# A change to a kernel

A Trainium2 kernel in raw Bass. Each change is traced through the code before it is run; then its result is given, and at the end why.

## The inputs

From the reference program:

~~~python
kernel_name = 'mk_pixart_seq_d1_seqx_r2_222b25'
~~~

The reference program's inputs, by name, type and shape:

~~~text
x: float32 [16, 256, 512]
cond_1024: float32 [16, 512]
ctx_1024: float32 [16, 256, 512]
L0_xcond_ln1_w: float32 [1024, 512]
L0_xcond_ln1_b: float32 [1024]
L0_xcond_ln2_w: float32 [1024, 512]
L0_xcond_ln2_b: float32 [1024]
L0_xcond_ln3_w: float32 [1024, 512]
L0_xcond_ln3_b: float32 [1024]
L0_xcond_qkv_w: float32 [1536, 512]
L0_xcond_sa_out_w: float32 [512, 512]
L0_xcond_q_w: float32 [512, 512]
L0_xcond_k_w: float32 [512, 512]
L0_xcond_v_w: float32 [512, 512]
L0_xcond_ca_out_w: float32 [512, 512]
L0_xcond_ffn_w1: float32 [2048, 512]
L0_xcond_ffn_b1: float32 [2048]
L0_xcond_ffn_w2: float32 [512, 2048]
L0_xcond_ffn_b2: float32 [512]
~~~

## The kernel

This version passes the check below. Parts that the changes do not touch are left out, as marked.

~~~python
from contextlib import ExitStack
import concourse.bass as bass
import numpy as np
from concourse import mybir
F32 = mybir.dt.float32
F32R = mybir.dt.float32r
ACT = mybir.ActivationFunctionType
ALU = mybir.AluOpType
AX = mybir.AxisListType
P = 128
EPS = 1e-5
ROPE_BASE = 10000.0
MATS = "qkvo"
KC = 4
T = 2
LAG = 8
def stage_order(B):
    N = 2 * B
    places = {}
    def put(place, *step):
        places.setdefault(place, []).append(step)
    def weight_rows(place, rows, gap):
        for n, row in enumerate(rows):
            if n < 4:
                put(place, "w_load", *row)
        for n, row in enumerate(rows):
            put(place + gap * (n + 1), "w_split", *row)
            if n + 4 < len(rows):
                put(place + gap * (n + 1), "w_load", *rows[n + 4])
    def layer_rows(layer, m):
        return [(layer, m, c) for c in range(KC)]
    def spread(first, count, units):
        last = {}
        for n, unit in enumerate(units):
            place = first + n * count // len(units)
            put(place, *unit)
            last[unit[:4]] = place
        return last
    def project(m, i, t):
        return [("project", m, i, t, c) for c in range(KC)]
    def turns(last):
        for step, place in last.items():
            put(place + 6, "rope_turn", *step[1:])
            put(place + 8, "rope_low", *step[1:])
            put(place + 8, "spill", *step[1:])
    def shares(*stretches):
        last = {}
        for first, count, units in stretches:
            last.update(spread(first, count, units))
        return last
# ... lines 51 to 97 left out
    for G in range(2 * N):
        for half in range(2):
# ... lines 100 to 119 left out
    for before, after in zip(rows["k"], rows["q"]):
# ... lines 121 to 124 left out
    for half in range(2):
        yield ("turn_x", 0, half)
    for half in range(2):
        yield ("x_high", 0, half)
        yield ("x_low", 0, half)
    for before, after in zip(rows["q"], rows["v"]):
# ... lines 131 to 134 left out
    for before, after in zip(rows["v"], rows["o"]):
# ... lines 136 to 154 left out
    HEADS = 16 * N
# ... lines 156 to 168 left out
def block_kernel(nc, x, condT, ctxT, lnT, lnb, attnT, w1T, b1, w2T, b2, cos, sin, pick, ident_in, x1, x2, out):
    B, L, D = x.shape
    HALF = cos.shape[2]
    HD = 2 * HALF
    H = D // HD
    F = b1.shape[1] * P
    HG = H // 2
    FC = F // P
    ROWS = 3 * HD
    OH = 4
    MROWS = ROWS + 2 * OH
    N_ITEMS = 2 * B
    EARLY = 3 * KC
    order = list(stage_order(B))
    kinds = {}
    nth = {}
    for step in order:
        kinds[step[0]] = kinds.get(step[0], 0) + 1
        nth[step] = kinds[step[0]]
    products, raw_turn = {}, {}
    for step in order:
# ... lines 190 to 201 left out
    NW = 4
    slot_loads, turn = [0] * NW, 0
    for step in order:
# ... lines 205 to 214 left out
    for step in order:
        if step in raw_turn:
# ... lines 217 to 222 left out
    for step in order:
        if step[0] in ("rope_turn", "turn_x"):
# ... lines 225 to 228 left out
    NB = 4
    score_users = [step for step in order if step[0] in ("scores", "weigh", "max_turn")]
    score_turn = {step: n for n, step in enumerate(score_users)}
    NS = 3
    with ExitStack() as whole:
        turned = {m: nc.dram_tensor(f"{m}_turned", (2, D, 2, L), F32, kind="Internal").ap() for m in "qk"}
        def sem(name):
            return whole.enter_context(nc.semaphore(name))
        def keep(name, shape, dt=F32):
            return whole.enter_context(nc.sbuf_tensor(name, shape, dt))
        ident = keep("ident", [P, P])
        gb = keep("gb", [P, 3, 2 * KC, B])
        neg_half = keep("neg_half", [P, 4])
# ... lines 242 to 244 left out
        b1_sb = keep("b1_sb", [P, F // P])
        x_out, b1_in = sem("x_out"), sem("b1_in")
        def hidden_row(k):
            c = k // 2
            if k % 2 == 0:
                return w1T[:, c * P:(c + 1) * P].rearrange("(k p) f -> p k f", p=P)
            return w2T[c * P:(c + 1) * P, :]
        def hidden_view(k, raw):
            return raw.rearrange("p (k f) -> p k f", k=KC) if k % 2 == 0 else raw
        w_split = sem("w_split")
        with ExitStack() as stage:
            def sb(name, shape, dt=F32):
                return stage.enter_context(nc.sbuf_tensor(name, shape, dt))
            w_raw = sb("w_raw", [P, NW, D])
            ln_b = sb("ln_b", [P, 3, 2 * KC])
            cond_sb = sb("cond_sb", [P, KC, B])
            cos_sb = sb("cos_sb", [P, T, 2, HALF])
            pick_sb = sb("pick_sb", [P, OH])
            sin_sb = sb("sin_sb", [P, T, 2, 2, HALF])
            xn = sb("xn", [P, T, D])
            stats = sb("stats", [P, T, 6])
            mv = sb("mv", [P, T, 2])
            rstd_in = sb("rstd_in", [P, T])
            rstd = sb("rstd", [P, T])
            xT = sb("xT", [P, KC, L])
            (x_hi, ctx_hi), (x_lo, ctx_lo) = ([both[:, n, :, :] for n in range(2)] for both in (xx_hi, xx_lo))
            rope_c = [sb(f"rope_c{n}", [P, D]) for n in range(2)]
            rope_s = sb("rope_s", [P, D])
            NT = 2
            rot_hi, rot_lo = (sb(f"rot_{part}", [P, NT, KC, P], F32R) for part in ("hi", "lo"))
            NG = 3
            qT = sb("qT", [MROWS, NG, HG, L], F32R)
            kT = sb("kT", [MROWS, NG, HG, L], F32R)
            NV = 3
            v_sb = [sb(f"v_sb{n}", [P, T, D]) for n in range(NV)]
            neg_max = [sb(f"neg_max{n}", [P, T, HG]) for n in range(2)]
            max_parts = sb("max_parts", [P, 2, T, 2, OH])
            maxT = [sb(f"maxT{n}", [2 * OH, L], F32R) for n in range(2)]
            NP = 6
            prob = sb("prob", [P, NP, T, L])
            sums_sb = sb("sums_sb", [P, NP, L])
            ones = sb("ones", [P, HD])
            den_inv = sb("den_inv", [P, L])
            o_sb = sb("o_sb", [P, L])
            o_hi = sb("o_hi", [P, KC, L], F32R)
            o_lo = sb("o_lo", [P, KC, L], F32R)
            def psum(name, n):
                return stage.enter_context(nc.psum_tensor(name, [P, n, 512], F32))
            ps_s = psum("ps_s", NS)
            ps_g = psum("ps_g", NB)
            ps_o = psum("ps_o", 1)
            first_mods = [prob.rearrange("p n t l -> p (n t l)")[:, c * 2 * D:(c + 1) * 2 * D] for c in range(KC - 1)]
            first_mods.append(sums_sb.rearrange("p n l -> p (n l)")[:, 0:2 * D])
            first_in = [sem(f"first_mod_in{c}") for c in range(KC)]
            small_in = {name: sem(f"{name}_in") for name in ("cond", "lnb", "ident", "pick", "cos", "sin")}
            x_in, res_in, ctx_in = (sem(n) for n in ("x_in", "res_in", "ctx_in"))
            max_in = [sem(f"max_in{n}") for n in range(2)]
            raw_in = [sem(f"raw_in{n}") for n in range(NW)]
            spilled = {m: [sem(f"spilled_{m}{t}") for t in range(T)] for m in "qk"}
            stack_in = {m: [sem(f"stack_{m}{n}") for n in range(2)] for m in "qk"}
            STACKS = {"q": 2, "k": 3}
            mod_done, x_turned, product_done, rope_turned, scores_done, max_turned, weigh_done, mix_done, rows_used = (
                sem(n) for n in ("mod_done", "x_turned", "product_done", "rope_turned", "scores_done",
                                 "max_turned", "weigh_done", "mix_done", "rows_used"))
            w_hi_done, x_full, x_hi_done, ctx_hi_done, rot_hi_done, v_done, maxes_copied, exp_done, log_done, den_inverted, o_hi_done = (
                sem(n) for n in ("w_hi_done", "x_full", "x_hi_done", "ctx_hi_done", "rot_hi_done", "v_done",
                                 "maxes_copied", "exp_done", "log_done", "den_inverted", "o_hi_done"))
            constants_set, picked, mod_added, gb_ready, norm_stats, norm_means, norm_var, x_normed, x_low_done, ctx_low_done = (
                sem(n) for n in ("constants_set", "picked", "mod_added", "gb_ready", "norm_stats", "norm_means", "norm_var",
                                 "x_normed", "x_low_done", "ctx_low_done"))
            cos_done, rope_taken, rot_lo_done, max_done, max_hi_done, max_split, o_divided, o_lo_done, res_added = (
                sem(n) for n in ("cos_done", "rope_taken", "rot_lo_done", "max_done", "max_hi_done",
                                 "max_split", "o_divided", "o_lo_done", "res_added"))
            rstd_done, rope_added, ones_set, halves_added = (sem(n) for n in ("rstd_done", "rope_added", "ones_set", "halves_added"))
            def bank(step):
                return bank_turn[step] % NB
            def bank_left(step):
                n = bank_turn[step] - NB
                if n < 0:
                    return None
                old = bank_users[n]
                if old[0] == "project":
                    m, i, t = old[1:4]
                    if m == "v":
                        return v_done, values[i, t]
                    if m == "o":
                        return res_added, sums[i, t]
                    return rope_taken, ropes[m, i, t]
                if old[0] == "rope_turn":
                    return rot_lo_done, nth[old]
                if old[0] == "turn_x":
                    return x_full, nth[old]
                return mod_added, old[1] + 1
            def score_bank(step):
                return score_turn[step] % NS
            def scores_left(step):
                n = score_turn[step] - NS
                if n < 0:
                    return None
                old = score_users[n]
                return {"scores": max_done, "weigh": exp_done, "max_turn": maxes_copied}[old[0]], nth[old]
            def sides(m, i):
                if m == "o":
                    return o_hi, o_lo
                if i < B and i % 2 == 0 or B <= i < N_ITEMS and m in "kv" or i == N_ITEMS + 1:
                    return ctx_hi, ctx_lo
                return x_hi, x_lo
            def x_users(i):
                before = i - 2 if i < B or i > N_ITEMS else i - 1
                readers = "qkv" if before < B else "q" if i <= N_ITEMS else "kv"
                return max(products[m, before, t] for m in readers for t in range(T))
            def raw_left(step):
                for old in raw_before[step]:
                    if old[0] == "w_load":
                        yield w_split, nth["w_split", *old[1:]]
                    else:
                        yield mod_done, nth["mod", *old[1:]]
            def x_ready(m, i, c):
                if m == "o":
                    return o_lo_done, KC * i + c + 1
                half = c // 2
                if m in "kv" and i >= B:
                    return ctx_low_done, 2 * (i - B) + half + 1
                return x_low_done, nth["x_low", i, half]
            def last_use(m, layer, c):
                return nth["project", m, layer * B + B - 1, 1, c]
            def rot_free(n):
                m, i, t = list(ropes)[n - 1 - NT]
                return spilled[m][t], 32 * (i + 1)
            def attention_tensor(eng):
                for step in order:
# ... lines 376 to 382 left out
                    if kind == "mod":
# ... lines 384 to 394 left out
                        for m in range(2 * KC):
                            ins = eng.matmul(ps_g[:, b, m * B:(m + 1) * B], row[:, m * P:(m + 1) * P], cond_sb[:, c, :],
                                             start=c == 0 and m == 0, stop=c == KC - 1, skip_group_check=True)
                        ins.then_inc(mod_done, 1)
                    elif kind == "turn_x":
                        i, half = step[1:]
                        if i == 0 and half == 0:
                            eng.wait_ge(small_in["ident"], 16)
                        eng.wait_ge(x_normed, T * (i + 1))
                        for c in range(2):
                            for t in range(T):
                                k = 2 * half + c
                                ins = eng.transpose(ps_g[:, bank(step), c * L + t * P:c * L + (t + 1) * P],
                                                    xn[:, t, k * P:(k + 1) * P], ident[:, :])
                        ins.then_inc(x_turned, 1)
                    elif kind == "project":
                        m, i, t, c = step[1:]
# ... lines 412 to 414 left out
                        eng.wait_ge(*x_ready(m, i, c))
                        eng.wait_ge(w_split, nth["w_split", layer, m, c])
                        hi, lo = sides(m, i)
                        for j, (a, w) in enumerate(((hi, w_hi), (hi, w_lo), (lo, w_hi))):
                            ins = eng.matmul(ps_g[:, b, :], a[:, c, t * P:(t + 1) * P], w[:, row, :],
                                             start=c == 0 and j == 0, stop=c == KC - 1 and j == 2)
                        ins.then_inc(product_done if c == KC - 1 else rows_used, 1)
                    elif kind == "rope_turn":
                        m, i, t = step[1:]
                        eng.wait_ge(rope_added, ropes[m, i, t])
                        turned = rope_c[ropes[m, i, t] % 2]
                        for c in range(KC):
                            ins = eng.transpose(ps_g[:, bank(step), c * P:(c + 1) * P], turned[:, c * P:(c + 1) * P], ident[:, :])
                        ins.then_inc(rope_turned, 1)
                    elif kind == "scores":
                        n = step[1]
                        G, j = divmod(n, HG)
                        if j == 0:
                            for m in "kq":
                                eng.wait_ge(stack_in[m][G % 2], 16 * STACKS[m] * (G // 2 + 1))
                        for t in range(T):
                            ins = eng.matmul(ps_s[:, score_bank(step), t * L:(t + 1) * L], qT[0:ROWS, G % NG, j, t * P:(t + 1) * P],
                                             kT[0:ROWS, G % NG, j, :], start=True, stop=True)
                        ins.then_inc(scores_done, 1)
                    elif kind == "max_turn":
                        G, half = step[1:]
                        eng.wait_ge(max_split, nth[step])
                        for t in range(T):
                            ins = eng.transpose(ps_s[0:2 * OH, score_bank(step), t * P:(t + 1) * P],
                                                max_parts[:, half, t, :, :].rearrange("p s h -> p (s h)"), ident[:, :])
                        ins.then_inc(max_turned, 1)
                    elif kind == "weigh":
                        n = step[1]
                        G, j = divmod(n, HG)
                        if j % OH == 0:
                            eng.wait_ge(max_in[j // OH], 16 * (G + 1))
                        if n == 0:
                            eng.wait_ge(picked, 2 * NG)
                        for t in range(T):
                            ins = eng.matmul(ps_s[:, score_bank(step), t * L:(t + 1) * L], kT[:, G % NG, j, t * P:(t + 1) * P],
                                             qT[:, G % NG, j, :], start=True, stop=True)
                        ins.then_inc(weigh_done, 1)
                    elif kind == "mix":
                        quad = step[1]
                        i, c = divmod(quad, KC)
                        eng.wait_ge(exp_done, OH * (quad + 1))
                        if c == 0:
                            eng.wait_ge(v_done, values[i, 1])
                        if quad:
                            eng.wait_ge(o_divided, quad)
                        for k in range(T):
                            for j in range(OH):
                                ins = eng.matmul(ps_o[j * HD:(j + 1) * HD, 0, 0:L],
                                                 v_sb[i % NV][:, k, c * P + j * HD:c * P + (j + 1) * HD],
                                                 prob[:, (OH * quad + j) % NP, k, :], start=k == 0, stop=k == T - 1)
                        if quad == 0:
                            eng.wait_ge(ones_set, 1)
                        eng.wait_ge(halves_added, OH * (quad + 1))
                        for j in range(OH):
                            ins = eng.matmul(ps_o[j * HD:(j + 1) * HD, 0, L:2 * L], ones[:, :],
                                             sums_sb[:, (OH * quad + j) % NP, :], start=True, stop=True)
                        ins.then_inc(mix_done, 1)
            def attention_scalar(eng):
                eng.preload_act_table_set("natural_log_exp_and_others")
                for step in order:
                    kind = step[0]
                    if kind == "w_split":
# ... lines 482 to 485 left out
                        if layer == 1:
                            used = nth["project", m, B - 1, 1, c] - products[m, B - 1, 1]
                            if c == KC - 1:
                                eng.wait_ge(product_done, products[m, B - 1, 1])
                            else:
                                eng.wait_ge(rows_used, used + 1)
                        if layer == "ffn":
                            eng.wait_ge(product_done, products[MATS[m // KC], 2 * B - 1, 1])
                        eng.activation(w_hi[:, row, :], w_raw[:, slot, :], ACT.Copy).then_inc(w_hi_done, 1)
                    elif kind == "turn_x":
                        i, half = step[1:]
# ... lines 497 to 499 left out
                        if i and half == 0:
                            if i < B or i >= N_ITEMS:
                                eng.wait_ge(x_low_done, nth["x_low", i - 1, 1])
                            else:
                                eng.wait_ge(ctx_low_done, 2 * (i - B + 1))
                        eng.wait_ge(x_turned, nth[step])
                        for c in range(2):
                            k = 2 * half + c
                            ins = eng.activation(xT[:, k, :], ps_g[:, bank(step), c * L:(c + 1) * L], ACT.Identity,
                                                 bias=gb[:, layer, KC + k, b:b + 1], scale=gb[:, layer, k, b:b + 1])
                        ins.then_inc(x_full, 1)
                    elif kind == "x_high":
                        i, half = step[1:]
                        eng.wait_ge(x_full, nth[step])
                        if i >= 2 and half == 0:
                            eng.wait_ge(product_done, x_users(i))
                        ks = slice(2 * half, 2 * half + 2)
                        eng.activation(sides("q", i)[0][:, ks, :], xT[:, ks, :], ACT.Copy).then_inc(x_hi_done, 1)
                    elif kind == "ctx_split":
                        i = step[1]
                        eng.wait_ge(ctx_in, 16 * (i - B + 1))
                        before, readers = (i - 1, "kv") if i > B else (i - 2, "qkv")
                        eng.wait_ge(product_done, max(products[m, before, t] for m in readers for t in range(T)))
                        for half in range(2):
                            ks = slice(2 * half, 2 * half + 2)
                            eng.activation(ctx_hi[:, ks, :], xT[:, ks, :], ACT.Copy).then_inc(ctx_hi_done, 1)
                    elif kind == "project" and step[1] == "v" and step[4] == KC - 1:
                        i, t = step[2:4]
                        eng.wait_ge(product_done, products["v", i, t])
                        if i >= NV and t == 0:
                            eng.wait_ge(mix_done, KC * (i - NV + 1))
                        eng.activation(v_sb[i % NV][:, t, :], ps_g[:, bank(("project", "v", i, t, 0)), :],
                                       ACT.Copy).then_inc(v_done, 1)
                    elif kind == "rope_turn":
                        m, i, t = step[1:]
                        eng.wait_ge(rope_turned, nth[step])
                        n = nth[step]
                        if n > NT:
                            eng.wait_ge(*rot_free(n))
                        eng.activation(rot_hi[:, n % NT, :, :],
                                       ps_g[:, bank(step), :].rearrange("p (c l) -> p c l", l=P),
                                       ACT.Copy).then_inc(rot_hi_done, 1)
                    elif kind == "max_copy":
                        G, half = step[1:]
                        step = ("max_turn", G, half)
                        eng.wait_ge(max_turned, nth[step])
                        if G:
                            eng.wait_ge(max_in[half], 16 * G)
                        eng.activation(maxT[half][:, :], ps_s[0:2 * OH, score_bank(step), 0:L], ACT.Copy).then_inc(maxes_copied, 1)
                        eng.wait_ge(maxes_copied, nth[step])
                        if G >= NG:
                            eng.wait_ge(weigh_done, HG * (G - NG) + OH * (half + 1))
                        eng.dma_start(qT[ROWS:MROWS, G % NG, OH * half:OH * (half + 1), :].bitcast(F32),
                                      maxT[half][:, :].bitcast(F32).unsqueeze(1).broadcast_to([2 * OH, OH, L])
                                      ).then_inc(max_in[half], 16)
                    elif kind == "weigh":
                        n = step[1]
                        eng.wait_ge(weigh_done, n + 1)
                        if n >= NP:
                            eng.wait_ge(mix_done, (n - NP) // OH + 1)
                        eng.activation(prob[:, n % NP, :, :].rearrange("p t l -> p (t l)"), ps_s[:, score_bank(step), :], ACT.Exp).then_inc(exp_done, 1)
                    elif kind == "invert":
                        quad = step[1]
                        eng.wait_ge(mix_done, quad + 1)
                        if quad:
                            eng.wait_ge(den_inverted, quad)
                            eng.wait_ge(o_divided, quad)
                        eng.activation(den_inv[:, :], ps_o[:, 0, L:2 * L], ACT.Ln).then_inc(log_done, 1)
                        eng.wait_ge(log_done, quad + 1)
                        eng.activation(den_inv[:, :], den_inv[:, :], ACT.Exp, scale=-1.0).then_inc(den_inverted, 1)
                    elif kind == "o_split":
                        quad = step[1]
                        i, c = divmod(quad, KC)
                        eng.wait_ge(o_divided, quad + 1)
                        if i and c == 0:
                            eng.wait_ge(product_done, products["o", i - 1, 1])
                        eng.activation(o_hi[:, c, :], o_sb[:, :], ACT.Copy).then_inc(o_hi_done, 1)
            def attention_vector(eng):
                eng.memset(neg_half[:, :], -0.5).then_inc(constants_set, 1)
                for step in order:
                    kind = step[0]
                    if kind == "stats":
                        i, t = step[1:]
                        eng.wait_ge(x_in, 16 * (i + 1))
                        if i:
                            eng.wait_ge(norm_means, T * i)
                        eng.bn_stats(stats[:, t, :], xn[:, t, :]).then_inc(norm_stats, 1)
                    elif kind == "norm":
                        i = step[1]
                        eng.wait_ge(norm_stats, T * (i + 1))
                        if i:
                            eng.wait_ge(x_normed, T * i)
                        for t in range(T):
                            eng.bn_aggr(mv[:, t, :], stats[:, t, :]).then_inc(norm_means, 1)
                        eng.wait_ge(norm_means, T * (i + 1))
                        if i:
                            eng.wait_ge(rstd_done, i)
                        eng.tensor_scalar(rstd_in[:, :], mv[:, :, 1], EPS, None, ALU.add).then_inc(norm_var, 1)
                    elif kind == "scale":
                        i, t = step[1:]
                        eng.wait_ge(rstd_done, i + 1)
                        eng.tensor_scalar(xn[:, t, :], xn[:, t, :], mv[:, t, 0:1], rstd[:, t:t + 1],
                                          ALU.subtract, ALU.mult).then_inc(x_normed, 1)
                    elif kind == "mod" and step[2] == KC - 1:
                        n = step[1]
                        if n == 0:
                            eng.wait_ge(small_in["lnb"], 16)
                        eng.wait_ge(mod_done, nth[step])
                        eng.tensor_tensor(gb[:, n, :, :],
                                          ps_g[:, bank(("mod", n, 0)), 0:2 * KC * B].rearrange("p (m b) -> p m b", b=B),
                                          ln_b[:, n, :].unsqueeze(2).broadcast_to([P, 2 * KC, B]), ALU.add).then_inc(mod_added, 1)
                        eng.wait_ge(mod_added, n + 1)
                        eng.tensor_scalar(gb[:, n, 0:KC, :], gb[:, n, 0:KC, :], 1.0, None, ALU.add).then_inc(gb_ready, 1)
                    elif kind == "w_split":
                        layer, m, c = step[1:]
                        slot = raw_turn["w_load", layer, m, c][0]
                        row = m if layer == "ffn" else MATS.index(m) * KC + c
                        eng.wait_ge(w_hi_done, nth[step])
                        eng.tensor_tensor(w_lo[:, row, :], w_raw[:, slot, :], w_hi[:, row, :].bitcast(F32),
                                          ALU.subtract).then_inc(w_split, 1)
                    elif kind == "pick":
                        eng.wait_ge(small_in["pick"], 2 * 16)
                        for r in range(NG):
                            for half in range(2):
                                eng.tensor_copy(kT[ROWS:MROWS, r, OH * half:OH * (half + 1), :],
                                                pick_sb[ROWS:MROWS, :].unsqueeze(2).broadcast_to([2 * OH, OH, L])).then_inc(picked, 1)
                    elif kind == "project" and step[1] in "qk" and step[4] == KC - 1:
                        m, i, t = step[1:4]
# ... lines 628 to 633 left out
                        if n > 2:
                            before = list(ropes)[n - 3]
                            eng.wait_ge(rope_turned, nth["rope_turn", *before])
                        eng.tensor_tensor(rope_c[n % 2][:, :].rearrange("p (h d) -> p h d", d=HALF),
                                          ps_g[:, b, :].rearrange("p (h d) -> p h d", d=HALF),
                                          cos_sb[:, t, "kq".index(m), :].unsqueeze(1).broadcast_to([P, 2 * H, HALF]),
                                          ALU.mult).then_inc(cos_done, 1)
                        if n > 1:
                            eng.wait_ge(rope_added, n - 1)
                        eng.tensor_tensor(rope_s[:, :].rearrange("p (h s d) -> p h s d", s=2, d=HALF),
                                          ps_g[:, b, :].rearrange("p (h s d) -> p h s d", s=2, d=HALF)[:, :, ::-1, :],
                                          sin_sb[:, t, "kq".index(m), :, :].unsqueeze(1).broadcast_to([P, H, 2, HALF]),
                                          ALU.mult).then_inc(rope_taken, 1)
                    elif kind == "project" and step[1] == "o" and step[4] == KC - 1:
# ... lines 648 to 652 left out
                                          ALU.add).then_inc(res_added, 1)
                    elif kind == "rope_low":
                        m, i, t = step[1:]
                        turned = ("rope_turn", m, i, t)
                        n = nth[step]
                        if n > NT:
                            eng.wait_ge(*rot_free(n))
                        eng.wait_ge(rot_hi_done, n)
                        eng.tensor_tensor(rot_lo[:, n % NT, :, :], ps_g[:, bank(turned), :].rearrange("p (c l) -> p c l", l=P),
                                          rot_hi[:, n % NT, :, :].bitcast(F32), ALU.subtract).then_inc(rot_lo_done, 1)
                    elif kind == "scores":
                        n = step[1]
                        G, j = divmod(n, HG)
                        eng.wait_ge(scores_done, n + 1)
                        if j == 0 and G >= 2:
                            eng.wait_ge(max_split, 2 * (G - 1))
                        eng.tensor_reduce(neg_max[G % 2][:, :, j], ps_s[:, score_bank(step), :].rearrange("p (t l) -> p t l", l=L),
                                          AX.X, ALU.max, negate=True).then_inc(max_done, 1)
                    elif kind == "max_split":
                        G, half = step[1:]
                        eng.wait_ge(max_done, HG * G + OH * (half + 1))
                        if G:
                            eng.wait_ge(max_turned, nth["max_turn", G - 1, half])
                        mine = neg_max[G % 2][:, :, OH * half:OH * (half + 1)]
                        eng.tensor_copy(max_parts[:, half, :, 0, :].bitcast(F32R), mine).then_inc(max_hi_done, 1)
                        eng.wait_ge(max_hi_done, nth[step])
                        eng.tensor_tensor(max_parts[:, half, :, 1, :], mine, max_parts[:, half, :, 0, :],
                                          ALU.subtract).then_inc(max_split, 1)
                    elif kind == "divide":
                        quad = step[1]
                        eng.wait_ge(den_inverted, quad + 1)
                        if quad:
                            eng.wait_ge(o_lo_done, quad)
                        eng.tensor_tensor(o_sb[:, :], ps_o[:, 0, 0:L], den_inv[:, :], ALU.mult).then_inc(o_divided, 1)
            def attention_gpsimd(eng):
                eng.memset(ones[:, :], 1.0).then_inc(ones_set, 1)
                eng.wait_ge(constants_set, 1)
                for step in order:
                    kind = step[0]
                    if kind == "norm":
                        i = step[1]
                        eng.wait_ge(norm_var, i + 1)
                        if i:
                            eng.wait_ge(x_normed, T * i)
                        eng.tensor_tensor(rstd[:, :], rstd_in[:, :], neg_half[:, 0:T], ALU.pow).then_inc(rstd_done, 1)
                    elif kind == "x_low":
                        i, half = step[1:]
                        ks = slice(2 * half, 2 * half + 2)
                        eng.wait_ge(x_hi_done, nth["turn_x", i, half])
                        hi, lo = sides("q", i)
                        eng.tensor_tensor(lo[:, ks, :], xT[:, ks, :], hi[:, ks, :].bitcast(F32), ALU.subtract).then_inc(x_low_done, 1)
# ... lines 704 to 720 left out
                    elif kind == "weigh":
                        n = step[1]
                        eng.wait_ge(exp_done, n + 1)
                        if n >= NP:
                            eng.wait_ge(mix_done, (n - NP) // OH + 1)
                        eng.tensor_tensor(sums_sb[:, n % NP, :], prob[:, n % NP, 0, :], prob[:, n % NP, 1, :],
                                          ALU.add).then_inc(halves_added, 1)
            def attention_sync(eng):
                def load_x(i):
                    layer, b = divmod(i, B)
                    if i:
                        eng.wait_ge(x_turned, nth["turn_x", i - 1, 1])
                    if layer:
                        eng.wait_ge(x_out, 16 * (i - B + 1))
                    eng.dma_start(xn[:, :, :], (x, x1, x2)[layer][b].rearrange("(t p) d -> p t d", p=P)).then_inc(x_in, 16)
                load_x(0)
                eng.dma_start(cond_sb[:, :, :], condT.rearrange("(c p) b -> p c b", p=P)).then_inc(small_in["cond"], 16)
                eng.dma_start(ln_b[:, :, :], lnb).then_inc(small_in["lnb"], 16)
                eng.dma_start(ident[:, :], ident_in).then_inc(small_in["ident"], 16)
                for s in range(2):
                    eng.dma_start(pick_sb[ROWS + s * OH:ROWS + (s + 1) * OH, :], pick[0:OH, 0:OH]).then_inc(small_in["pick"], 16)
                eng.dma_start(cos_sb[:, :, :, :], cos.rearrange("(t p) m d -> p t m d", p=P)).then_inc(small_in["cos"], 16)
                eng.dma_start(sin_sb[:, :, :, :, :], sin.rearrange("(t p) m s d -> p t m s d", p=P)).then_inc(small_in["sin"], 16)
                for step in order:
# ... lines 745 to 767 left out
                    elif kind == "ctx_load":
                        i = step[1]
                        eng.wait_ge(x_low_done, nth["x_low", i - 1, 1])
                        eng.dma_start(xT[:, :, :], ctxT[i - B].rearrange("(c p) l -> p c l", p=P)).then_inc(ctx_in, 16)
                    elif kind == "spill":
# ... lines 773 to 783 left out
                    elif kind == "stack":
                        m, G = step[1:]
                        i, g = divmod(G, 2)
                        for t in range(T):
                            eng.wait_ge(spilled[m][t], 32 * (i + 1))
                        if G >= NG:
                            eng.wait_ge(weigh_done, HG * (G - NG + 1))
                        heads = turned[m][i % 2][g * HG * HD:(g + 1) * HG * HD]
                        if m == "q":
                            eng.dma_start(qT[0:2 * HD, G % NG, :, :].bitcast(F32),
                                          heads.rearrange("(h d) s l -> (d s) h l", d=HD)).then_inc(stack_in[m][g], 16)
                            eng.dma_start(qT[2 * HD:ROWS, G % NG, :, :].bitcast(F32),
                                          heads[:, 0].rearrange("(h d) l -> d h l", d=HD)).then_inc(stack_in[m][g], 16)
                        else:
                            for s in range(2):
                                eng.dma_start(kT[s:2 * HD:2, G % NG, :, :].bitcast(F32),
                                              heads[:, 0].rearrange("(h d) l -> d h l", d=HD)).then_inc(stack_in[m][g], 16)
                            eng.dma_start(kT[2 * HD:ROWS, G % NG, :, :].bitcast(F32),
                                          heads[:, 1].rearrange("(h d) l -> d h l", d=HD)).then_inc(stack_in[m][g], 16)
                    elif kind == "res_load":
# ... lines 804 to 819 left out
        with ExitStack() as stage:
            def sb(name, shape, dt=F32):
                return stage.enter_context(nc.sbuf_tensor(name, shape, dt))
            U = 4 * P
            UT = U // P
            NU = B * L // U
            PER = U // L
            more_hi, more_lo = (sb(f"f_w_{part}", [P, 2 * FC - 4 * KC, D], F32R) for part in ("hi", "lo"))
            NR = 4
# ... lines 829 to 840 left out
            NH = 2
# ... lines 842 to 844 left out
            ps_y = stage.enter_context(nc.psum_tensor("ps_y", [P, UT, 512], F32))
            ps_h = stage.enter_context(nc.psum_tensor("ps_h", [P, 2, 512], F32))
            ps_x = stage.enter_context(nc.psum_tensor("ps_x", [P, 2, 512], F32))
            b2_in = sem("b2_in")
            fx_in, fres_in, f_out = ([sem(f"{n}{j}") for j in range(PER)] for n in ("fx_in", "fres_in", "f_out"))
            fraw_in = [sem(f"fraw_in{n}") for n in range(NR)]
            fx_turned, up_done, down_done, y_done = (sem(n) for n in ("fx_turned", "up_done", "down_done", "y_done"))
            f_hi_done, fx_full, fx_hi_done, gelu_done, h_hi_done = (
                sem(n) for n in ("f_hi_done", "fx_full", "fx_hi_done", "gelu_done", "h_hi_done"))
# ... lines 854 to 857 left out
            def rows_of(which, c):
                k = 2 * c + which - 1
                if k < 4 * KC:
                    return w_hi[:, k, :], w_lo[:, k, :]
                return more_hi[:, k - 4 * KC, :], more_lo[:, k - 4 * KC, :]
# ... lines 863 to 880 left out
            def down_before(a):
                return a - NH + 1
            def hidden_tensor(eng):
                for step in hidden:
                    if step[0] == "turn":
# ... lines 886 to 890 left out
                        for t in range(UT):
                            ins = eng.transpose(ps_x[:, n % 2, t * P:(t + 1) * P], xn[:, t, k * P:(k + 1) * P], ident[:, :])
                        ins.then_inc(fx_turned, 1)
                    elif step[0] == "up":
                        u, c = step[1:]
# ... lines 896 to 905 left out
                        for j, (w, xx, k) in enumerate(products_of):
                            ins = eng.matmul(ps_h[:, a % 2, :].rearrange("p (j l) -> p j l", l=L), w[:, k * P:(k + 1) * P], xx[:, :, k, :],
                                             start=j == 0, stop=j == len(products_of) - 1)
                        ins.then_inc(up_done, 1)
                    elif step[0] == "down":
                        u, c = step[1:]
# ... lines 912 to 916 left out
                        for t in range(UT):
# ... lines 918 to 922 left out
                            if c == FC - 1:
                                ins.then_inc(y_done, 1)
                        if c < FC - 1:
                            ins.then_inc(down_done, 1)
            def downs(a):
                u, c = divmod(a, FC)
                if c == FC - 1:
                    return y_done, UT * (u + 1)
                return down_done, a + 1 - u
            def hidden_scalar(eng):
                for step in hidden:
                    if step[0] == "split":
                        k = step[1]
                        n = k - EARLY
                        eng.wait_ge(fraw_in[n % NR], 16 * (n // NR + 1))
                        eng.activation(rows_of(1 + k % 2, k // 2)[0], raw[n % NR][:, :], ACT.Copy).then_inc(f_hi_done, 1)
                    elif step[0] == "turn":
                        u, k = step[1:]
# ... lines 941 to 949 left out
                        if u >= 2 and k == 0:
                            eng.wait_ge(up_done, FC * (u - 1))
                        eng.activation(x_hi[u % 2][:, :, k, :], xT.rearrange("p (j l) -> p j l", l=L), ACT.Copy).then_inc(fx_hi_done, 1)
                    elif step[0] == "up":
                        u, c = step[1:]
# ... lines 955 to 962 left out
                        if a >= NH:
                            eng.wait_ge(*downs(a - NH))
                        eng.activation(h_hi[a % NH][:, :], h_sb[a % 2][:, :], ACT.Copy).then_inc(h_hi_done, 1)
            def hidden_vector(eng):
                eng.memset(half_sb[:, :], -0.5).then_inc(half_set, 1)
                for step in hidden:
                    if step[0] == "norm":
# ... lines 970 to 984 left out
                        for t in range(UT):
                            ins = eng.tensor_scalar(xn[:, t, :], xn[:, t, :], mv[:, t, 0:1], rstd[:, t:t + 1],
                                                    ALU.subtract, ALU.mult)
                        ins.then_inc(fx_normed, 1)
                    elif step[0] == "split":
                        k = step[1]
# ... lines 991 to 1011 left out
                def residual(u):
                    for j in range(PER):
                        eng.wait_ge(fres_in[j], 16 * (u + 1))
                    for t in range(UT):
                        eng.tensor_tensor(f_res[:, t, :], f_res[:, t, :], b2_sb[:, :], ALU.add).then_inc(b2_added, 1)
# ... lines 1017 to 1029 left out
                def load(u, dst, loaded):
                    if u == NU - 1:
                        eng.wait_ge(x_out, 16 * N_ITEMS)
                    for j in range(PER):
                        eng.dma_start(dst[:, j * T:(j + 1) * T, :],
                                      x2[u * PER + j].rearrange("(t p) d -> p t d", p=P)).then_inc(loaded[j], 16)
                def load_row(k):
                    n = k - EARLY
                    eng.dma_start(hidden_view(k, raw[n % NR][:, :]), hidden_row(k)).then_inc(fraw_in[n % NR], 16)
# ... lines 1039 to 1066 left out
def rope_tables(length, half):
    inv_freq = (1.0 / np.float32(ROPE_BASE) ** (np.arange(half, dtype=np.float32) / np.float32(half))).astype(np.float32)
    ang = np.arange(length, dtype=np.float32)[:, None] * inv_freq[None, :]
    cos = np.cos(ang).astype(np.float32)
    sin = np.sin(ang).astype(np.float32)
    cos, sin = (np.stack([a, a * np.float32((2 * half) ** -0.5)], 1).astype(np.float32) for a in (cos, np.stack([-sin, sin], 1)))
    return cos, sin
def kernel(x, cond_1024, ctx_1024, L0_xcond_ln1_w, L0_xcond_ln1_b, L0_xcond_ln2_w, L0_xcond_ln2_b,
# ... lines 1075 to 1079 left out
    B, L, D = a["x"].shape
    half = 16
# ... lines 1082 to 1087 left out
    arrays = {
# ... lines 1089 to 1100 left out
        "pick": np.tile(np.eye(D // (2 * half) // 2, dtype=np.float32), (2, 1)),
# ... lines 1102 to 1105 left out
    ins = [nc.dram_tensor(f"in_{n}", v.shape, mybir.dt.from_np(v.dtype), kind="ExternalInput").ap() for n, v in arrays.items()]
    x1, x2 = (nc.dram_tensor(n, (B, L, D), F32, kind="Internal").ap() for n in ("x_after_self", "x_after_cross"))
    out = nc.dram_tensor("out_y", (B, L, D), F32, kind="ExternalOutput").ap()
# ... lines 1109 to 1112 left out
~~~

## The check

Each version is built for the chip and then run in the instruction-level simulator with its race detector on. The run must end, and the outputs must be finite and agree with the reference within bounds. A version can fail by a data race, a semaphore race, a deadlock, NaN or inf, wrong values, a read of memory that it has not written, or a refusal by the build. The simulator fills memory that was never written with NaN and refuses most reads of bytes that still belong to an earlier tile.

## Change 1, to the kernel above

~~~diff
--- before.py
+++ after.py
@@ -278,8 +278,7 @@
             NV = 3
             v_sb = [sb(f"v_sb{n}", [P, T, D]) for n in range(NV)]
             neg_max = [sb(f"neg_max{n}", [P, T, HG]) for n in range(2)]
-            max_parts = sb("max_parts", [P, 2, T, 2, OH])
-            maxT = [sb(f"maxT{n}", [2 * OH, L], F32R) for n in range(2)]
+            max_parts = sb("max_parts", [P, 2, T, MROWS])
             NP = 6
             prob = sb("prob", [P, NP, T, L])
             sums_sb = sb("sums_sb", [P, NP, L])
@@ -298,7 +297,6 @@
             first_in = [sem(f"first_mod_in{c}") for c in range(KC)]
             small_in = {name: sem(f"{name}_in") for name in ("cond", "lnb", "ident", "pick", "cos", "sin")}
             x_in, res_in, ctx_in = (sem(n) for n in ("x_in", "res_in", "ctx_in"))
-            max_in = [sem(f"max_in{n}") for n in range(2)]
             raw_in = [sem(f"raw_in{n}") for n in range(NW)]
             spilled = {m: [sem(f"spilled_{m}{t}") for t in range(T)] for m in "qk"}
             stack_in = {m: [sem(f"stack_{m}{n}") for n in range(2)] for m in "qk"}
@@ -309,6 +307,7 @@
             w_hi_done, x_full, x_hi_done, ctx_hi_done, rot_hi_done, v_done, maxes_copied, exp_done, log_done, den_inverted, o_hi_done = (
                 sem(n) for n in ("w_hi_done", "x_full", "x_hi_done", "ctx_hi_done", "rot_hi_done", "v_done",
                                  "maxes_copied", "exp_done", "log_done", "den_inverted", "o_hi_done"))
+            parts_cleared = sem("parts_cleared")
             constants_set, picked, mod_added, gb_ready, norm_stats, norm_means, norm_var, x_normed, x_low_done, ctx_low_done = (
                 sem(n) for n in ("constants_set", "picked", "mod_added", "gb_ready", "norm_stats", "norm_means", "norm_var",
                                  "x_normed", "x_low_done", "ctx_low_done"))
@@ -439,15 +438,17 @@
                     elif kind == "max_turn":
                         G, half = step[1:]
                         eng.wait_ge(max_split, nth[step])
+                        if G == 0:
+                            eng.wait_ge(parts_cleared, 1)
                         for t in range(T):
-                            ins = eng.transpose(ps_s[0:2 * OH, score_bank(step), t * P:(t + 1) * P],
-                                                max_parts[:, half, t, :, :].rearrange("p s h -> p (s h)"), ident[:, :])
+                            ins = eng.transpose(ps_s[0:MROWS, score_bank(step), t * P:(t + 1) * P],
+                                                max_parts[:, half, t, :], ident[:, :])
                         ins.then_inc(max_turned, 1)
                     elif kind == "weigh":
                         n = step[1]
                         G, j = divmod(n, HG)
                         if j % OH == 0:
-                            eng.wait_ge(max_in[j // OH], 16 * (G + 1))
+                            eng.wait_ge(maxes_copied, nth["max_turn", G, j // OH])
                         if n == 0:
                             eng.wait_ge(picked, 2 * NG)
                         for t in range(T):
@@ -543,15 +544,11 @@
                         G, half = step[1:]
                         step = ("max_turn", G, half)
                         eng.wait_ge(max_turned, nth[step])
-                        if G:
-                            eng.wait_ge(max_in[half], 16 * G)
-                        eng.activation(maxT[half][:, :], ps_s[0:2 * OH, score_bank(step), 0:L], ACT.Copy).then_inc(maxes_copied, 1)
-                        eng.wait_ge(maxes_copied, nth[step])
                         if G >= NG:
                             eng.wait_ge(weigh_done, HG * (G - NG) + OH * (half + 1))
-                        eng.dma_start(qT[ROWS:MROWS, G % NG, OH * half:OH * (half + 1), :].bitcast(F32),
-                                      maxT[half][:, :].bitcast(F32).unsqueeze(1).broadcast_to([2 * OH, OH, L])
-                                      ).then_inc(max_in[half], 16)
+                        eng.activation(qT[ROWS:MROWS, G % NG, OH * half:OH * (half + 1), :],
+                                       ps_s[ROWS:MROWS, score_bank(step), 0:L].unsqueeze(1).broadcast_to([2 * OH, OH, L]),
+                                       ACT.Copy).then_inc(maxes_copied, 1)
                     elif kind == "weigh":
                         n = step[1]
                         eng.wait_ge(weigh_done, n + 1)
@@ -576,6 +573,7 @@
                         eng.activation(o_hi[:, c, :], o_sb[:, :], ACT.Copy).then_inc(o_hi_done, 1)
             def attention_vector(eng):
                 eng.memset(neg_half[:, :], -0.5).then_inc(constants_set, 1)
+                eng.memset(max_parts[:, :, :, 0:ROWS], 0.0).then_inc(parts_cleared, 1)
                 for step in order:
                     kind = step[0]
                     if kind == "stats":
@@ -674,9 +672,9 @@
                         if G:
                             eng.wait_ge(max_turned, nth["max_turn", G - 1, half])
                         mine = neg_max[G % 2][:, :, OH * half:OH * (half + 1)]
-                        eng.tensor_copy(max_parts[:, half, :, 0, :].bitcast(F32R), mine).then_inc(max_hi_done, 1)
+                        eng.tensor_copy(max_parts[:, half, :, ROWS:ROWS + OH].bitcast(F32R), mine).then_inc(max_hi_done, 1)
                         eng.wait_ge(max_hi_done, nth[step])
-                        eng.tensor_tensor(max_parts[:, half, :, 1, :], mine, max_parts[:, half, :, 0, :],
+                        eng.tensor_tensor(max_parts[:, half, :, ROWS + OH:MROWS], mine, max_parts[:, half, :, ROWS:ROWS + OH],
                                           ALU.subtract).then_inc(max_split, 1)
                     elif kind == "divide":
                         quad = step[1]
~~~

### Trace

1. The hunks in the diff's order.
   - `max_parts` changes from `[P, 2, T, 2, OH]` to `[P, 2, T, MROWS]`, and the two `maxT` buffers go.
   - The semaphores `max_in0` and `max_in1` go.
   - The semaphore `parts_cleared` arrives.
   - The tensor `max_turn` waits on `parts_cleared` when `G == 0`, and its transposes write `ps_s[0:MROWS, ...]`. The tensor `weigh` waits on `maxes_copied` instead of `max_in`.
   - The scalar `max_copy` loses the `max_in` wait, the `maxT` write, its own `maxes_copied` wait and the DMA. It now waits on `weigh_done` and writes `qT[ROWS:MROWS, ...]` straight from `ps_s`.
   - The vector engine gains a memset of `max_parts[:, :, :, 0:ROWS]`.
   - The vector `max_split` writes columns `ROWS:ROWS + OH` and `ROWS + OH:MROWS`.

2. Sizes. `half = 16` makes HD 32, so `ROWS = 3 * HD` is 96 and `MROWS` is 104. `KC = 4` rows of 128 give D = 512, hence H = 16 and HG = 8. T = 2 gives L = 256. `max_parts` grows from 128 to 2·2·104·4 = 1664 bytes per partition, and the two `maxT` take away 2·256·4 = 2048. Space shrinks by 512 bytes. Semaphores fall by one. Space is no concern.

3. Is every column of `max_parts` written before the transpose reads it? The read is `max_parts[:, half, t, :]`, 104 columns. Columns 0 to 95 come from the memset over both halves and both t. Columns 96 to 99 come from the `tensor_copy`, and 100 to 103 from the `tensor_tensor` that increments `max_split`. The first max_turn waits for `max_split`, and `if G == 0: eng.wait_ge(parts_cleared, 1)` covers both halves. Later turns sit behind that on the tensor queue. No unwritten column remains.

4. Can later vector writes destroy the zeros, or race with the transpose? The writes touch columns 96 to 103 only. For G > 0 they wait for `max_turned` at `nth["max_turn", G - 1, half]`, the previous reader of that half. Memset and copies touch disjoint bytes. `max_hi_done` still orders the high part before the subtraction that reads it. Closed.

5. Does the transpose stay legal and put rows where they are read? Its input is [128, 104] and its output [104, 128], with the same 128-partition `ident`, all fp32. The output starts at partition 0 and spans all four quadrants of one bank; t = 0 and t = 1 fill columns 0 to 127 and 128 to 255. Nothing accumulates, so the bits cleared by the second transpose matter to nobody. Output row r is input column r: rows 96 to 99 hold the high parts and rows 100 to 103 the low parts. The old flattening `p s h -> p (s h)` gave the same order in rows 0 to 7, which the DMA carried to 96 to 103.

6. Now the copy: `ps_s[ROWS:MROWS, score_bank(step), 0:L].unsqueeze(1).broadcast_to([2 * OH, OH, L])` is [8, 4, 256] with a zero step in the middle, and the output `qT[96:104, G % NG, 4*half:4*half+4, :]` is [8, 4, 256]. Both start at partition 96, eight partitions, inside the last quadrant. ScalarE may read PSUM in fp32 and write SBUF, as the Trainium skill's PSUM page states in its engine table. The partition step stays in dim 0, and the zero step lies along the free dimension. The read stays within one 2 KiB bank. The output dtype is F32R, as `maxT` was, so the same rounding falls on the same values. The operand holds.

7. Is the bank protected on both sides? The reader waits for `max_turned` at `nth[step]`. The next user of that bank is three score users later, and `scores_left` maps max_turn to `maxes_copied`, which is now incremented by the very instruction that reads PSUM. The wait that applies `scores_left` in attention_tensor lies in omitted lines; the diff leaves it alone. The wider write to 104 partitions is inside the full bank that this guard releases, so no other reader of quadrants 1 to 3 is newly exposed.

8. Does `weigh` see the rows? Previously it waited for the DMA count `16 * (G + 1)`. Now for j = 0 and j = 4 it waits for `maxes_copied` at `nth["max_turn", G, j // OH]`. If max_turns run in step order (0,0), (0,1), (1,0), the values are 1, 2, 3. All increments come from ScalarE copies, one per max_copy, and the queue is strict FIFO by the Trainium skill's PSUM page. `scores_left` already relied on that numbering. The increment is attached to the writing activation, so completion implies the rows are in `qT`. Rows 0 to 95 were already waited for by the `scores` steps of that G on the same engine.

9. Can the new write overrun an older reader of the slot? For G = 3, half 0, the wait is `weigh_done` ≥ 8·0 + 4 = 4, so heads 0 to 3 of G = 0 are finished; half 1 asks for 8. That is the pair of head ranges being overwritten. For G = 4 half 0 it asks for 12, heads 8 to 11, slot 1. `scores` and `stack` touch `qT[0:ROWS]` only. The write-after-read order is kept.

10. Does moving the `weigh_done` wait in front of the bank release create a cycle? Formerly the PSUM copy freed the bank before that wait. Take G = 3: max_turn(3, 0) needs `max_split`, which needs `max_done` 28, so scores 24 to 27 ran. Score 24 waits for both `stack_in` counts, and stack 3 on sync waits `weigh_done, HG * (G - NG + 1)` = 8. Thus before max_turned can rise for G = 3, weigh_done is already at least 8, which satisfies both 4 and 8. The same holds for every later G: 8·(G − 2) exceeds or equals the copy's demand 8·(G − 3) + 4 or + 8. No cycle arises.

11. What waits went with the removed code? `max_in[half]` at 16·G protected `maxT` against the DMA still reading it, and the own `maxes_copied` wait ordered ScalarE's write before that DMA. Both buffer and DMA are gone. Every printed use of `max_in` and `maxT` is replaced; omitted lines cannot be checked for either name. `parts_cleared` is created once, incremented once and waited for at 1. The added memset follows the memset of `neg_half`, reads nothing and delays nobody in a loop.

12. Weighing. No fault was found. The riskiest new access is the ScalarE write of `qT[96:104]`, now made after a moved wait: reuse is closed by `eng.wait_ge(weigh_done, HG * (G - NG) + OH * (half + 1))`, and the reader by the `maxes_copied` wait in `weigh`. The residual risk is a builder rule on the broadcast PSUM read, for which the code shows no obstacle. The forecast is that the version passes.

Verdict before the run: it passes the check (chance of passing: 90 in 100).

### Result

The version passed the check. It also gave the right result on a Trainium2 chip.

## Why change 1 passed

A near version was refused by the build:

~~~text
AssertionError: matmul: the stationary operand (lhsT) lowers to [[32, 128], [0, 13], [1, 8]], which must be a [K, M] pattern with exactly one free dimension (got 3 dims including the partition dim); slice or rearrange lhsT so its free dims merge (the compiler back end: "RHS AP can only have one free dimension")
  line 1103, in kernel: block_kernel(nc, *ins, x1, x2, out)
  line 809, in block_kernel: block.tensor(attention_tensor)
  line 441, in attention_tensor: ins = eng.transpose(ps_s[0:MROWS, score_bank(step), t * P:(t + 1) * P],
~~~

From that version to this one (the hunks that bear on the fault; one other is left out):

~~~diff
--- before.py
+++ after.py
@@ -279,5 +279,5 @@
             v_sb = [sb(f"v_sb{n}", [P, T, D]) for n in range(NV)]
             neg_max = [sb(f"neg_max{n}", [P, T, HG]) for n in range(2)]
-            max_parts = sb("max_parts", [P, 2, T, 2 * OH])
+            max_parts = sb("max_parts", [P, 2, T, MROWS])
             NP = 6
             prob = sb("prob", [P, NP, T, L])
@@ -438,7 +439,9 @@
                         G, half = step[1:]
                         eng.wait_ge(max_split, nth[step])
+                        if G == 0:
+                            eng.wait_ge(parts_cleared, 1)
                         for t in range(T):
                             ins = eng.transpose(ps_s[0:MROWS, score_bank(step), t * P:(t + 1) * P],
-                                                max_parts[:, half, t, :].unsqueeze(1).broadcast_to([P, MROWS // (2 * OH), 2 * OH]), ident[:, :])
+                                                max_parts[:, half, t, :], ident[:, :])
                         ins.then_inc(max_turned, 1)
                     elif kind == "weigh":
@@ -571,4 +574,5 @@
             def attention_vector(eng):
                 eng.memset(neg_half[:, :], -0.5).then_inc(constants_set, 1)
+                eng.memset(max_parts[:, :, :, 0:ROWS], 0.0).then_inc(parts_cleared, 1)
                 for step in order:
                     kind = step[0]
@@ -669,7 +673,7 @@
                             eng.wait_ge(max_turned, nth["max_turn", G - 1, half])
                         mine = neg_max[G % 2][:, :, OH * half:OH * (half + 1)]
-                        eng.tensor_copy(max_parts[:, half, :, 0:OH].bitcast(F32R), mine).then_inc(max_hi_done, 1)
+                        eng.tensor_copy(max_parts[:, half, :, ROWS:ROWS + OH].bitcast(F32R), mine).then_inc(max_hi_done, 1)
                         eng.wait_ge(max_hi_done, nth[step])
-                        eng.tensor_tensor(max_parts[:, half, :, OH:2 * OH], mine, max_parts[:, half, :, 0:OH],
+                        eng.tensor_tensor(max_parts[:, half, :, ROWS + OH:MROWS], mine, max_parts[:, half, :, ROWS:ROWS + OH],
                                           ALU.subtract).then_inc(max_split, 1)
                     elif kind == "divide":
~~~

The change lands the eight max rows on PSUM partitions 96 to 103, so that ScalarE can copy them straight to `qT[ROWS:MROWS, ...]`. The transpose must therefore present 104 columns, and the near version broke in how those columns are formed.

The near version repeated 8 stored columns 13 times with `.unsqueeze(1).broadcast_to([P, MROWS // (2 * OH), 2 * OH])`. Its operand lowered to `[[32, 128], [0, 13], [1, 8]]`: a zero step and a unit step cannot merge. The message states the rule: the stationary operand must have exactly one free dimension.

Here `max_parts` has `MROWS` real columns, and `max_parts[:, half, t, :]` is 104 consecutive elements, a single free dimension by the code's shapes.

Here the real columns get real bytes. `eng.memset(max_parts[:, :, :, 0:ROWS], 0.0)` fills columns 0 to 95, and `eng.wait_ge(parts_cleared, 1)` orders it before the first transpose. The two vector writes fill 96 to 99 and 100 to 103 before `max_split` rises. No run without that memset is shown.

ScalarE's broadcast read of `ps_s[ROWS:MROWS, ...]` has a zero step too, but the quoted rule is about lhsT. `maxes_copied`, attached to that copy, orders it before `weigh`.

The trace in hindsight. The forecast was right. Steps 3 and 5 covered the rows that are read: columns 96 to 103 from the two vector writes, a [128, 104] input and rows arriving at 96 to 103. Step 5 gave the shape but never tested the one-free-dimension rule that refused the near version. Step 12 put the doubt on the broadcast PSUM read; the build accepted it, so that doubt is settled, and the separate chip run gave the right result. Step 10 recounts correctly: `max_done` 28 and `weigh_done` 8 for G = 3. Step 7 leaned on the omitted wait that applies `scores_left`, and step 8 on an assumed order of the max turns.

To carry over. When a transpose input is padded so that its rows land on chosen PSUM partitions, check that the stationary operand lowers to one free dimension.
